# A change to a kernel

A Trainium2 kernel in raw Bass. Each change is traced through the code before it is run; then its result is given, and at the end why.

## The inputs

The reference program's inputs, by name, type and shape:

~~~text
L0_attn_x: float32 [1, 4096, 256]
L0_attn_w_in_local: float32 [768, 256]
L0_attn_b_in_local: float32 [768]
L0_attn_w_out_local: float32 [256, 256]
L0_attn_b_out_local: float32 [256]
L0_attn_w_in_global: float32 [768, 256]
L0_attn_b_in_global: float32 [768]
L0_attn_w_out_global: float32 [256, 256]
L0_attn_b_out_global: float32 [256]
L0_ffn_gate_weight: float32 [32, 256]
L0_ffn_e_score_correction_bias: float32 [32]
L0_ffn_experts_gate_up: float32 [32, 256, 256]
L0_ffn_experts_down: float32 [32, 256, 128]
L0_ffn_shared_gate_w: float32 [256, 256]
L0_ffn_shared_up_w: float32 [256, 256]
L0_ffn_shared_down_w: float32 [256, 256]
~~~

## The kernel

This version passes the check below. Parts that the changes do not touch are left out, as marked.

~~~python
from contextlib import ExitStack
import numpy as np
import concourse.bass as bass
from concourse import mybir
F32 = mybir.dt.float32
I32 = mybir.dt.int32
U32 = mybir.dt.uint32
ALU = mybir.AluOpType
ACT = mybir.ActivationFunctionType
X_AXIS = mybir.AxisListType.X
P = 128
D = 256
KC = D // P
T = 4096
NT = T // P
E = 32
I = 128
SI = 256
TOPK = 6
NG = 8
GS = E // NG
TOPG = 4
SCALE = 2.5
HALF = 0.5
SEG = 64
NSEG = T // SEG
HL, HDL = 8, 32
HG, HDG = 4, 64
EPS = 1e-5
ROW = D + 2 * E
COL_W, COL_DEST = D, D + E
CAP = T + P
DUMMY = E * CAP
NOWHERE = 2 * T * TOPK
NB = 224
MAGIC = 0x5F3759DF
def positive(eng, sem, value):
    if isinstance(value, int) and value <= 0:
        return
    eng.wait_ge(sem, value)
def by_pairs(eng, n, body):
    body(0, 0)
    body(1, 1)
    with eng.Fori(1, n // 2) as pair:
        body(pair * 2, 0)
        body(pair * 2 + 1, 1)
def visits(i, r, n, per):
    return per * (i // n) if isinstance(i, int) else i * (per // n) - (per // n) * r
def exists(i):
    return not isinstance(i, int) or 0 <= i < NT
def pair_exists(p):
    return not isinstance(p, int) or 0 <= p < NT // 2
def pairs_by_two(eng, body, last):
    body(0, 0)
    body(1, 1)
    with eng.Fori(1, NT // 4 - 1) as g:
        body(g * 2, 0)
        body(g * 2 + 1, 1)
    for p in range(NT // 2 - 2, last):
        body(p, p % 2)
class Steps:
    def __init__(self, eng, sem):
        self.eng, self.sem, self.base, self.n = eng, sem, 0, 0
    def rebase(self, base):
        self.base, self.n = base, 0
    def did(self, ins):
        ins.then_inc(self.sem, 1)
        self.n += 1
    def sync(self):
        self.eng.wait_ge(self.sem, self.base + self.n)
    def then(self, ins):
        self.did(ins)
        self.sync()
    def then_alone(self, ins, passed):
        self.then(ins)
        self.eng.sem_inc(passed, 1)
def build(nc, x_in, gate_t, gate_bias, wgu_in, wdn_in, wsg_in, wsu_in, wsd_in,
          wi_l, bi_l, wo_l, bo_l, wi_g, bi_g, wo_g, bo_g, out):
    ctx = ExitStack()
    with ctx:
        def sb(name, shape, dt=F32):
            return ctx.enter_context(nc.sbuf_tensor(name, shape, dt))
        def sem(name):
            return ctx.enter_context(nc.semaphore(name))
        rows_dram = nc.dram_tensor("dispatch_rows", [DUMMY + P, ROW], F32).ap()
        answers_dram = nc.dram_tensor("answers", [T * TOPK, D], F32).ap()
        xnt_dram = nc.dram_tensor("normed_transposed", [NT, P, D], F32).ap()
        wgu = sb("wgu", [P, KC, E * 2 * I])
        wdn = sb("wdn", [P, E * D])
        wsgu = sb("wsgu", [P, KC, 2 * SI])
        wsd = sb("wsd", [P, SI // P, D])
        wgate = sb("wgate", [P, KC, E])
        wil = sb("wil", [P, KC, 3 * D])
        wol = sb("wol", [P, KC, D])
        wig = sb("wig", [P, KC, 3 * D])
        wog = sb("wog", [P, KC, D])
        bil = sb("bil", [P, 3 * KC])
        big = sb("big", [P, 3 * KC])
        bout = sb("bout", [P, 2, D])
        gbias = sb("gbias", [P, E])
        ident = sb("ident", [P, P])
        ones = sb("ones", [P, P])
        before = sb("before", [P, P])
        seg_mean = sb("seg_mean", [P, 2])
        iota_e = sb("iota_e", [P, E])
        iota_cap = sb("iota_cap", [P, E])
        iota_thr = sb("iota_thr", [P, E])
        iota_blk = sb("iota_blk", [P, 2])
        tok6 = sb("tok6", [P, NT])
        magic = sb("magic", [P, 1])
        padt = sb("padt", [P, ROW])
        xres = sb("xres", [P, NT, D])
        mv = sb("mv", [P, NT, 2])
        rstd = sb("rstd", [P, NT])
        newt = sb("newt", [P, 3, NT])
        stats = sb("stats", [P, 6])
        mv4 = sb("mv4", [P, 4, 2])
        stats4 = sb("stats4", [P, 4, 6])
        rstd4 = sb("rstd4", [P, 4])
        xnt = sb("xnt", [P, 2, D])
        ex = sb("ex", [P, 2, E])
        sc = sb("sc", [P, 2, E])
# ... lines 123 to 129 left out
        ti8 = sb("ti8", [P, 2, 8], U32)
        oh = sb("oh", [P, 2, TOPK, E])
        ohs = sb("ohs", [P, 2, TOPK, E])
        msk = sb("msk", [P, 2, E])
        nth = sb("nth", [P, 2, E])
# ... lines 135 to 138 left out
        base = sb("base", [P, E])
# ... lines 140 to 146 left out
        rows = blk
# ... lines 148 to 155 left out
        didx = sb("didx", [P, 4], I32)
        ans = sb("ans", [P, 2, TOPK * D])
        HALF_ANS = TOPK // 2 * D
        red = [[sb("red", [P, D])[:], hb[:].rearrange("p j i -> p (j i)")],
# ... lines 160 to 164 left out
        diag = ssg[:].rearrange("p j (a b) -> p (j a) b", a=2)
        flat = ans[:].rearrange("p j n -> p (j n)")
        cmp_ = flat[:, 0:E * E].rearrange("p (e j) -> p e j", e=E)
        at = [0]
        def share(*shape):
            n = int(np.prod(shape))
            v = flat[:, at[0]:at[0] + n]
            at[0] += n
            if len(shape) == 2:
                v = v.rearrange("p (a b) -> p a b", a=shape[0])
            return v
        xn2 = share(D)
        xn2t = share(D)
        qkt = share(4, P)
        ssub = share(HL, SEG)
        pt = share(HL, P)
        osb = share(D)
        ot = share(D)
        vv = sb("vv", [P, 2, D])
        smax = sb("smax", [P, HL])
        nmax = sb("nmax", [P, HL])
        psum_ = sb("psum_", [P, HL])
        prob = sb("prob", [P, HL, P])
        rden = sb("rden", [P, HL])
        selt = sb("selt", [NSEG, P])
        glob = sb("glob", [NSEG, D])
        bvb = hsh[:].rearrange("p j s -> p (j s)")[:, 0:2 * KC * NSEG].rearrange("p (k s) -> p k s", k=2 * KC)
        ps = ctx.enter_context(nc.psum_tensor("ps", [P, 8, 512], F32))
        ld_x = [sem(f"ld_x{k}") for k in range(3)]
        ld_gate = sem("ld_gate")
        ld_small = sem("ld_small")
        ld_exp = sem("ld_exp")
        consts = sem("consts")
        vstep = sem("vector_step")
        vpassed = sem("vector_passed")
        ppassed = sem("pool_passed")
        pstep = sem("pool_step")
# ... lines 202 to 240 left out
        class CombineSems:
            def __init__(self, n):
                s = lambda name: sem(f"{name}_{n}")
                self.ans = [[s(f"cb_ans{half}_{j}") for j in range(2)] for half in range(2)]
                self.xs = [s(f"cb_xs{q}") for q in range(4)]
                self.gu = s("cb_gu")
                self.sg = s("cb_sg")
                self.h = s("cb_h")
                self.d = s("cb_d")
                self.red = [s("cb_red0"), s("cb_red1")]
                self.part = s("cb_part")
                self.sum = s("cb_sum")
                self.out = s("cb_out")
        R = [RouteSems(n) for n in range(2)]
        X = [ExpertSems(n) for n in range(2)]
        C = [CombineSems(n) for n in range(2)]
        m_xn = sem("mean_xn")
        m_mm = sem("mean_mm")
        g_v = sem("glob_vector")
        g_p = sem("glob_tensor")
        g_a = sem("glob_scalar")
        a_xn = sem("at_xn")
        a_xt = sem("at_xt")
        a_xts = sem("at_xts")
        a_qk = sem("at_qk")
        a_qks = sem("at_qks")
        a_v = sem("at_v")
        a_vs = sem("at_vs")
        a_s = sem("at_s")
        a_max = sem("at_max")
        a_ex = sem("at_ex")
        a_pr = sem("at_prob")
        a_pt = sem("at_pt")
        a_pts = sem("at_pts")
        a_o = sem("at_o")
        a_ots = sem("at_ots")
        a_sel = sem("at_sel")
        a_out = sem("at_out")
        a_x2 = sem("at_x2")
        N_SMALL = 16 * 12
        X_PIECES = (0, 4, 8, NT)
        def load_inputs(sp):
            x_tiles = x_in.rearrange("b (n p) d -> p (b n) d", p=P)
            for k in range(3):
                sp.dma_start(xres[:, X_PIECES[k]:X_PIECES[k + 1], :],
                             x_tiles[:, X_PIECES[k]:X_PIECES[k + 1], :]).then_inc(ld_x[k], 16)
                if k == 0:
                    sp.dma_start(wgate[:], gate_t.rearrange("(c p) e -> p c e", p=P)).then_inc(ld_gate, 16)
                    sp.dma_start(gbias[:], gate_bias.rearrange("(a e) -> a e", a=1).to_broadcast([P, E])
                                 ).then_inc(ld_gate, 16)
        def load_dense(sp):
# ... lines 292 to 299 left out
            for k, b in enumerate((bo_l, bo_g)):
                sp.dma_start(bout[:, k, :], b.rearrange("(a d) -> a d", a=1).to_broadcast([P, D])
                             ).then_inc(ld_small, 16)
            sp.wait_ge(consts, N_CONST)
            sp.dma_start(rows_dram[DUMMY:DUMMY + P, :], padt[:]).then_inc(ld_small, 16)
        def load_experts(sp, p):
            assert E == NT
            sp.dma_start(wdn[:, bass.ds(p * (2 * D), 2 * D)], wdn_in[:, bass.ds(p * (2 * D), 2 * D)]
                         ).then_inc(ld_exp, 16)
            for c in range(KC):
                part = bass.ds(p * (4 * I), 4 * I)
                sp.dma_start(wgu[:, c, part], wgu_in[c][:, part]).then_inc(ld_exp, 16)
        def sp_route(sp, s, more=None):
            def store(i, j):
                sp.wait_ge(s.xts, i + 1)
                sp.dma_start(xnt_dram[bass.ds(i, 1)].rearrange("a p d -> (a p) d"),
                             xnt[:, j, :]).then_inc(s.store[j], 16)
            def pair(p):
                for j in range(2):
                    store(p * 2 + j, j)
                if more:
                    more(p)
# ... lines 322 to 324 left out
        def pad_experts(eng, r, s, half):
            eng.wait_ge(r.ends, 1)
            with eng.Fori(0, E // 2) as k:
                first = eng.value_load(ptab[0:1, bass.ds(k * 2 + half, 1)], min_val=0, max_val=DUMMY - P)
                eng.dma_start(rows_dram[bass.ds(first, P), :], padt[:]).then_inc(s.pad[half], 16)
        def sp_experts(sp, r, s):
            sp.wait_ge(s.tab, 1)
            for q in range(4):
                sp.wait_ge(r.scat[q], 16 * TOPK * (NT // 4))
            for j in range(2):
                sp.wait_ge(s.pad[j], 16 * (E // 2))
            sp.wait_ge(ld_small, N_SMALL)
            def body(g, peeled):
                for q in range(4):
                    n = g * 4 + q
                    first = sp.value_load(itab[0:1, bass.ds(n + 2 * P, 1)], min_val=0, max_val=DUMMY)
                    if not peeled:
                        sp.wait_ge(s.tx, n - 3)
                        sp.wait_ge(s.pick, n * 2 - 6)
                    sp.dma_start(blk[:, q, :], rows_dram[bass.ds(first, P), :]).then_inc(s.ld[q], 16)
            body(0, True)
            with sp.Fori(1, NB // 4) as g:
                body(g, False)
        def sp_combine(sp, x, s, r, last):
            for q in range(4):
                sp.wait_ge(x.scat[q], 16 * (NB // 4))
            for j in range(2):
                sp.wait_ge(r.store[j], 16 * (NT // 2))
            ans_v = answers_dram.rearrange("(n p k) d -> n p (k d)", p=P, k=TOPK)
            def load_tokens(i, q):
                sp.dma_start(xs[:, q, :], xnt_dram[bass.ds(i, 1)].rearrange("a p d -> (a p) d")
                             ).then_inc(s.xs[q], 16)
            def load_answers(i, j):
                for half in range(2):
                    positive(sp, s.red[half], i - 1)
                    part = slice(half * HALF_ANS, (half + 1) * HALF_ANS)
                    sp.dma_start(ans[:, j, part], ans_v[bass.ds(i, 1)][:, :, part].rearrange("a p d -> (a p) d")
                                 ).then_inc(s.ans[half][j], 16)
            for q in range(4):
                load_tokens(q, q)
            for q in range(2):
                load_answers(q, q % 2)
            with sp.Fori(0, NT // 4 - 1) as g:
                for q in range(4):
                    i = g * 4 + (q + 4)
                    sp.wait_ge(s.gu, i - 3)
                    load_tokens(i, q)
                    load_answers(i - 2, q % 2)
            for q in range(2, 4):
                load_answers(NT - 4 + q, q % 2)
        def make_consts(pool):
            st = Steps(pool, pstep)
            st.did(pool.memset(ones[:], 1.0))
            st.did(pool.memset(sel[:, 2, :], 0.0))
            st.did(pool.memset(padt[:, 0:COL_DEST], 0.0))
            st.did(pool.memset(padt[:, COL_DEST:ROW], float(NOWHERE)))
            st.did(pool.memset(prob[:], 0.0))
            st.did(pool.memset(seg_mean[:], 1.0 / SEG))
            st.sync()
            pool.affine_select(out=ident[:], in_=ones[:], compare_op=ALU.is_equal, fill=0.0, base=0,
                               pattern=[[-1, P]], channel_multiplier=1).then_inc(consts, 1)
            pool.affine_select(out=before[:], in_=ones[:], compare_op=ALU.is_gt, fill=0.0, base=0,
                               pattern=[[1, P]], channel_multiplier=-1).then_inc(consts, 1)
            st.then(pool.affine_select(out=seg_mean[:, 0:1], in_=seg_mean[:, 0:1], compare_op=ALU.is_gt,
                                       fill=0.0, base=SEG, pattern=[[0, 1]], channel_multiplier=-1))
            pool.affine_select(out=seg_mean[:, 1:2], in_=seg_mean[:, 1:2], compare_op=ALU.is_ge,
                               fill=0.0, base=-SEG, pattern=[[0, 1]], channel_multiplier=1).then_inc(consts, 1)
            def iota(dst, pattern, first, mul):
                pool.iota(dst, pattern=pattern, base=first, channel_multiplier=mul,
                          allow_small_or_imprecise_dtypes=True).then_inc(consts, 1)
            iota(iota_e[:], [[1, E]], 0, 0)
            iota(iota_cap[:], [[CAP, E]], 0, 0)
            iota(iota_thr[:], [[P, E]], 0, 0)
            iota(iota_blk[:], [[P, 2]], 0, 1)
            iota(tok6[:], [[TOPK * P, NT]], -1, TOPK)
            iota(magic[:], [[0, 1]], MAGIC, 0)
        N_CONST = 9
        def pool_route(pool, s):
            def body(g, q0):
                p = g * 2 + q0 // 2
                pool.wait_ge(s.slots, p + 1)
                pool.wait_ge(s.rx, p + 1)
                pool.sem_inc(s.take, 1)
                for q in (q0, q0 + 1):
                    for k in range(TOPK):
                        pool.indirect_dma_start(
                            out=rows_dram, out_offset=bass.IndirectOffsetOnAxis(ap=idx[:, q, k:k + 1], axis=0),
                            in_=rows[:, q, :], in_offset=None).then_inc(s.scat[q], 16)
            with pool.Fori(0, NT // 4) as g:
                body(g, 0)
                body(g, 2)
        def pool_experts(pool, s):
            with pool.Fori(0, NB // 4) as g:
                for q in range(4):
                    pool.wait_ge(s.y, g * 4 + (q + 1))
                    pool.sem_inc(s.take, 1)
                    pool.indirect_dma_start(
                        out=answers_dram, out_offset=bass.IndirectOffsetOnAxis(ap=didx[:, q:q + 1], axis=0),
                        in_=yb[:, q, :], in_offset=None, bounds_check=T * TOPK - 1,
                        oob_is_err=False).then_inc(s.scat[q], 16)
        def pool_combine(pool, s):
            def body(i, j):
                for half in range(2):
                    pool.wait_ge(s.red[half], i + 1)
                    if half == 1:
                        pool.wait_ge(s.part, i * 2 + 1)
                    pool.sem_inc(ppassed, 1)
                    pool.tensor_tensor(xtile(i), xtile(i), red[half][j], ALU.add).then_inc(s.part, 1)
            by_pairs(pool, NT, body)
        QK, HD, VO, RT = 4, 5, 6, 7
        T2, OUT = 0, HD
        RK_ATTEND = 1
        AFTER_S = P
        LG0, RK0 = 2 * P, 2 * P + 2 * E
        def mm(out_, lhs, rhs, start=True, stop=True):
            return nc.tensor.matmul(out_, lhs, rhs, start=start, stop=stop)
        def pe_route_t(pe, s, i, q):
            pe.wait_ge(s.xn, i + 1)
            positive(pe, s.xts, i)
            for c in range(KC):
                m = pe.transpose(ps[:, RT, c * P:(c + 1) * P], xn[:, q, c * P:(c + 1) * P], ident[:])
            m.then_inc(s.xt, 1)
        def pe_route_lg(pe, s, i, q):
            pe.wait_ge(s.xts, i + 1)
            j = q % 2
            for c in range(KC):
                m = mm(ps[:, RT, LG0 + j * E:LG0 + (j + 1) * E], xnt[:, j, c * P:(c + 1) * P], wgate[:, c, :],
                       start=(c == 0), stop=(c == KC - 1))
            if j == 1:
                m.then_inc(s.lg, 1)
        def pe_route_rk(pe, s, p, bank):
            pe.wait_ge(s.sel, p + 1)
            rk = lambda k, n: ps[:, bank, RK0 + k * E:RK0 + (k + n) * E]
            mm(rk(0, 3), before[:], sel[:], stop=False)
            mm(rk(1, 2), ones[:], sel[:, 0:1, :].to_broadcast([P, 2, E]), start=False, stop=False)
            mm(rk(2, 1), ones[:], sel[:, 1, :], start=False).then_inc(s.rk, 1)
        def pe_route(pe, s):
            def transposed(p, k):
                if pair_exists(p):
                    for t in range(2):
                        if t == 0:
                            positive(pe, s.ex, p)
                        pe_route_t(pe, s, p * 2 + t, 2 * k + t)
                        pe_route_lg(pe, s, p * 2 + t, 2 * k + t)
            def body(p, k):
                transposed(p + 1, 1 - k)
                positive(pe, s.rkr, p)
                pe_route_rk(pe, s, p, VO)
            transposed(0, 0)
            pairs_by_two(pe, body, NT // 2)
        def pe_table(pe, s):
            pe.wait_ge(s.cnt, 1)
            for k in range(4):
                m = mm(ps[:, 0, k * P:(k + 1) * P], ones[:], diag[:, k, :])
            m.then_inc(s.bc, 1)
        TX, GU, HT, DN = 0, 2, 4, 6
        def pe_experts(pe, s):
# ... lines 482 to 489 left out
            def tx(n, q):
                pe.wait_ge(s.ld[q], 16 * (n // 4 + 1) if isinstance(n, int) else n * 4 + (16 - 4 * q))
                for c in range(KC):
                    m = pe.transpose(ps[:, TX + q % 2, c * P:(c + 1) * P], blk[:, q, c * P:(c + 1) * P], ident[:])
                m.then_inc(s.tx, 1)
            def step(n, q, first=False, m=None):
# ... lines 496 to 508 left out
                if m is None or n >= 2:
# ... lines 510 to 513 left out
                    positive(pe, s.y, n - 3)
                    mm(ps[:, DN + j, 0:D], hbt[:, j, :], wdn[:, bass.ds(e2 * D, D)]).then_inc(s.d, 1)
                if m is None or 1 <= n < NB + 1:
                    pe.wait_ge(s.h, n)
                    pe.transpose(ps[:, HT + 1 - j, 0:P], hb[:, 1 - j, :], ident[:]).then_inc(s.ht, 1)
                if m is None or n + 2 < NB:
                    tx(n + 2, (q + 2) % 4)
# ... lines 521 to 523 left out
        def pe_experts_run(pe, s):
            step = pe_experts(pe, s)
            for n in range(4):
                step(n, n % 4, m=0)
            with pe.Fori(1, NB // 4 - 1) as g:
                for q in range(4):
                    step(g * 4 + q, q)
            for n in range(NB - 4, NB + 2):
                step(n, n % 4, m=0)
        def pe_combine(pe, s):
            def gate_up(i, q):
                pe.wait_ge(s.xs[q], 16 * (i // 4 + 1) if isinstance(i, int) else i * 4 + (16 - 4 * q))
                for k in range(4):
                    for c in range(KC):
                        m = mm(ps[:, q % 2, k * P:(k + 1) * P], wsgu[:, c, k * P:(k + 1) * P],
                               xs[:, q, c * P:(c + 1) * P], start=(c == 0), stop=(c == KC - 1))
                m.then_inc(s.gu, 1)
            def down(i, q):
                j = q % 2
                pe.wait_ge(s.h, i + 1)
                positive(pe, s.sum, i - 3)
                for c in range(SI // P):
                    m = mm(ps[:, 2 + q, 0:D], hsh[:, j, c * P:(c + 1) * P], wsd[:, c, :],
                           start=(c == 0), stop=(c == SI // P - 1))
                m.then_inc(s.d, 1)
            gate_up(0, 0)
            for i in range(3):
                gate_up(i + 1, i + 1)
                down(i, i)
            with pe.Fori(1, NT // 4) as g:
                for q in range(4):
                    gate_up(g * 4 + q, q)
                    down(g * 4 + (q - 1), (q + 3) % 4)
            down(NT - 1, 3)
        def pe_means(pe):
            def body(i, j):
                pe.wait_ge(m_xn, i + 1)
                for c in range(KC):
                    m = mm(ps[:, 0, bass.ds(c * NSEG + 2 * i, 2)], rows[:, j, c * P:(c + 1) * P], seg_mean[:])
                m.then_inc(m_mm, 1)
            by_pairs(pe, NT, body)
        def pe_global(pe):
            pe.wait_ge(g_v, 1)
            xg = lambda c: xn2t[:, c * NSEG:(c + 1) * NSEG]
            for m_ in range(4):
                for c in range(KC):
                    m = mm(ps[:, 1, m_ * NSEG:(m_ + 1) * NSEG], wig[:, c, m_ * P:(m_ + 1) * P], xg(c),
                           start=(c == 0), stop=(c == KC - 1))
            m.then_inc(g_p, 1)
            for c in range(KC):
                m = mm(ps[0:NSEG, 2, 0:D], xg(c), wig[:, c, 2 * D:3 * D], start=(c == 0), stop=(c == KC - 1))
            m.then_inc(g_p, 1)
            pe.wait_ge(g_v, 2)
            for h in range(HG):
                r, c = HDG * (h % 2), h // 2
                m = mm(ps[0:NSEG, 3 + h % 2, c * NSEG:(c + 1) * NSEG], qkt[r:r + HDG, c, 0:NSEG],
                       qkt[r:r + HDG, 2 + c, 0:NSEG])
            m.then_inc(g_p, 1)
            pe.wait_ge(g_a, 2)
            for h in range(HG):
                m = pe.transpose(ps[0:NSEG, 5, h * NSEG:(h + 1) * NSEG], ssub[0:NSEG, h, :],
                                 ident[0:NSEG, 0:NSEG])
            m.then_inc(g_p, 1)
            pe.wait_ge(g_v, 4)
            for h in range(HG):
                m = mm(ps[0:NSEG, 6, h * HDG:(h + 1) * HDG], pt[0:NSEG, h, 0:NSEG],
                       osb[0:NSEG, h * HDG:(h + 1) * HDG])
            m.then_inc(g_p, 1)
            pe.wait_ge(g_v, 5)
            for c in range(KC):
                m = pe.transpose(ps[:, 7, c * NSEG:(c + 1) * NSEG], red[0][0][0:NSEG, c * P:(c + 1) * P],
                                 ident[0:NSEG, 0:NSEG])
            m.then_inc(g_p, 1)
            pe.wait_ge(g_v, 6)
            for c in range(KC):
                mm(ps[0:NSEG, 0, 0:D], ot[:, c * NSEG:(c + 1) * NSEG], wog[:, c, :], start=(c == 0), stop=False)
                mm(ps[0:NSEG, 0, 0:D], bvb[:, c, :], wol[:, c, :], start=False, stop=False)
                m = mm(ps[0:NSEG, 0, 0:D], bvb[:, KC + c, :], wog[:, c, :], start=False, stop=(c == KC - 1))
            m.then_inc(g_p, 1)
        def pe_qk(pe, i):
            pe.wait_ge(a_xts, i + 1)
            positive(pe, a_pts, i - 1)
            for q in range(4):
                for c in range(KC):
                    m = mm(ps[:, QK, q * P:(q + 1) * P], wil[:, c, q * P:(q + 1) * P],
                           xn2t[:, c * P:(c + 1) * P], start=(c == 0), stop=(c == KC - 1))
            m.then_inc(a_qk, 1)
        def pe_v(pe, i):
            positive(pe, a_vs, i)
            for c in range(KC):
                m = mm(ps[:, VO, 0:D], xn2t[:, c * P:(c + 1) * P], wil[:, c, 2 * D:3 * D],
                       start=(c == 0), stop=(c == KC - 1))
            m.then_inc(a_v, 1)
        def pe_t2(pe, i):
            pe.wait_ge(a_xn, i + 1)
            positive(pe, a_ex, i - 1)
            positive(pe, a_xts, i)
            for c in range(KC):
                m = pe.transpose(ps[:, T2, AFTER_S + c * P:AFTER_S + (c + 1) * P],
                                 xn2[:, c * P:(c + 1) * P], ident[:])
            m.then_inc(a_xt, 1)
        def pe_out(pe, i):
            pe.wait_ge(a_ots, i + 1)
            for c in range(KC):
                mm(ps[:, OUT, D:2 * D], ot[:, c * P:(c + 1) * P], wol[:, c, :],
                   start=(c == 0), stop=False)
            pe.wait_ge(a_sel, i + 1)
            mm(ps[:, OUT, D:2 * D], selt[:], glob[:], start=False, stop=True).then_inc(a_out, 1)
        def pe_mix(pe, i, j):
            pe.wait_ge(a_pts, i + 1)
            pe.wait_ge(a_vs, i + 1)
            for c in range(KC):
                for r in range(4):
                    h = 4 * c + r
                    m = mm(ps[HDL * r:HDL * (r + 1), HD, c * P:(c + 1) * P],
                           vv[:, j, h * HDL:(h + 1) * HDL], pt[:, h, :])
            m.then_inc(a_o, 1)
        def pe_attend(pe, i, j, between):
            def turn(place):
                if place in between:
                    between[place]()
# ... lines 645 to 677 left out
            def body(p, k):
                def first():
                    if pair_exists(p - 2):
                        pe.wait_ge(s.ex, p - 1)
                    pe_route_t(pe, s, p * 2 - 2, 2 * (1 - k))
                def ranks():
                    if pair_exists(p - 2):
                        pe.wait_ge(a_ex, min(p * 2 + 2, NT) if isinstance(p, int) else p * 2 + 2)
                        pe_route_rk(pe, s, p - 2, RK_ATTEND)
                def second():
                    pe_route_lg(pe, s, p * 2 - 2, 2 * (1 - k))
                    pe_route_t(pe, s, p * 2 - 1, 2 * (1 - k) + 1)
                def before_prob():
                    ranks()
                    if pair_exists(p - 1):
                        second()
                odd = {}
                odd["before prob"] = before_prob
                if pair_exists(p - 1):
                    odd["after v"] = first
                    odd["last"] = lambda: pe_route_lg(pe, s, p * 2 - 1, 2 * (1 - k) + 1)
                if pair_exists(p - 3):
                    pe.wait_ge(s.rkr, p - 2)
                if pair_exists(p):
                    pe_attend(pe, p * 2, 0, {})
                    pe_attend(pe, p * 2 + 1, 1, odd)
                else:
                    if p == NT // 2:
                        pe_mix(pe, NT - 1, 1)
                        pe_out(pe, NT - 1)
                    ranks()
                    if pair_exists(p - 1):
                        first()
                        second()
                        odd["last"]()
# ... lines 713 to 717 left out
        def act_route_xt(act, s, i, q):
            j = q % 2
            act.wait_ge(s.xt, i + 1)
            positive(act, s.store[j], visits(i, j, 2, 16))
            act.copy(xnt[:, j, :], ps[:, RT, 0:D]).then_inc(s.xts, 1)
        def act_route_ex(act, s, p):
            act.wait_ge(s.lg, p + 1)
            positive(act, s.sel, p)
            act.activation(ex[:], ps[:, RT, LG0:LG0 + 2 * E].rearrange("p (t e) -> p t e", t=2),
                           ACT.Exp, scale=-1.0).then_inc(s.ex, 1)
        def act_route_rows(act, s, p, k):
            for q in (2 * k, 2 * k + 1):
                positive(act, s.scat[q], visits(p, k, 2, 16 * TOPK))
            act.wait_ge(s.xn, p * 2 + 2)
            act.copy(rows[:, 2 * k:2 * k + 2, 0:D], xn[:, 2 * k:2 * k + 2, :]).then_inc(s.rx, 1)
        def act_route(act, s):
            def transposed(p, k):
                if pair_exists(p):
                    for t in range(2):
                        act_route_xt(act, s, p * 2 + t, 2 * k + t)
                    act_route_ex(act, s, p)
            def body(p, k):
                transposed(p + 1, 1 - k)
                act_route_rows(act, s, p, k)
            transposed(0, 0)
            pairs_by_two(act, body, NT // 2)
        def act_experts(act, s):
            def xt_copy(n, j):
                act.wait_ge(s.tx, n + 1)
                positive(act, s.gu, n - 1)
                act.copy(xbt[:, j, :], ps[:, TX + j, 0:D]).then_inc(s.xt, 1)
            def step(n, j, m=None):
                if m is None or n < NB:
                    act.wait_ge(s.gu, n + 1)
                    positive(act, s.h, n - 1)
                    act.activation(sg[:, j, :], ps[:, GU + j, 0:I], ACT.Silu).then_inc(s.sg, 1)
                if m is None or n >= 1:
                    act.wait_ge(s.ht, n)
                    positive(act, s.d, n - 2)
                    act.copy(hbt[:, 1 - j, :], ps[:, HT + 1 - j, 0:P]).then_inc(s.hts, 1)
                if m is None or n + 2 < NB:
                    xt_copy(n + 2, j)
            xt_copy(0, 0)
            xt_copy(1, 1)
            step(0, 0, m=0)
            step(1, 1, m=0)
            step(2, 0, m=0)
            step(3, 1, m=0)
            with act.Fori(2, NB // 2 - 1) as pair:
                step(pair * 2, 0)
                step(pair * 2 + 1, 1)
            for n in range(NB - 2, NB + 1):
                step(n, n % 2, m=0)
        def act_combine(act, s):
            def body(i, j):
                act.wait_ge(s.gu, i + 1)
                positive(act, s.h, i - 1)
                act.activation(ssg[:, j, :], ps[:, j, 0:SI], ACT.Silu).then_inc(s.sg, 1)
            by_pairs(act, NT, body)
        def act_global(act):
            act.wait_ge(g_p, 2)
            act.copy(osb[0:NSEG, :], ps[0:NSEG, 2, 0:D]).then_inc(g_a, 1)
            act.wait_ge(g_v, 3)
            act.activation(ssub[0:NSEG, 0:HG, :], ssub[0:NSEG, HG:2 * HG, :], ACT.Exp,
                           scale=float(HDG) ** -0.5).then_inc(g_a, 1)
        def act_v(act, i, j):
            act.wait_ge(a_v, i + 1)
            positive(act, a_o, i - 1)
            act.copy(vv[:, j, :], ps[:, VO, 0:D]).then_inc(a_vs, 1)
        def act_qk(act, i):
            act.wait_ge(a_qk, i + 1)
            positive(act, a_s, i)
            for m_ in range(2 * KC):
                a = act.activation(qkt[:, m_, :], ps[:, QK, m_ * P:(m_ + 1) * P], ACT.Identity,
                                   bias=bil[:, m_:m_ + 1])
            a.then_inc(a_qks, 1)
        def act_heads(act, i):
            act.wait_ge(a_o, i + 1)
            positive(act, a_out, i)
            act.copy(ot, ps[:, HD, 0:D]).then_inc(a_ots, 1)
            act.copy(selt[:].rearrange("s (g t) -> s g t", g=2),
                     ident[0:NSEG, bass.ds(i * 2, 2)].unsqueeze(2).to_broadcast([NSEG, 2, SEG])
                     ).then_inc(a_sel, 1)
        def act_xt(act, i):
            act.wait_ge(a_xt, i + 1)
            positive(act, a_v, i)
            act.copy(xn2t, ps[:, T2, AFTER_S:AFTER_S + D]).then_inc(a_xts, 1)
        def act_prob(act, i):
            act.wait_ge(a_pt, i + 1)
            positive(act, a_o, i)
            act.copy(pt, ps[:, QK:QK + 2, :].rearrange("p b (h q) -> p (b h) q", h=4)).then_inc(a_pts, 1)
        def act_attend(act, i, j, between):
            def turn(place):
                if place in between:
                    between[place]()
# ... lines 813 to 832 left out
            def body(p, k):
                even, odd = {}, {}
                if pair_exists(p - 2):
                    even["first"] = lambda: act_route_ex(act, s, p - 2)
                if pair_exists(p - 1):
                    odd["after v"] = lambda: act_route_xt(act, s, p * 2 - 2, 2 * (1 - k))
                def last():
                    if pair_exists(p - 1):
                        act_route_xt(act, s, p * 2 - 1, 2 * (1 - k) + 1)
                    if pair_exists(p - 2):
                        act_route_rows(act, s, p - 2, k)
                odd["last"] = last
                if pair_exists(p):
                    act_attend(act, p * 2, 0, even)
                    act_attend(act, p * 2 + 1, 1, odd)
                else:
                    act_route_ex(act, s, p - 2)
                    if p == NT // 2:
                        act_prob(act, NT - 1)
                        act_heads(act, NT - 1)
                        for t in range(2):
                            act_route_xt(act, s, p * 2 - 2 + t, 2 * (1 - k) + t)
                    act_route_rows(act, s, p - 2, k)
# ... lines 856 to 860 left out
        def inverse_root(st, var, y, a, b, steps=3):
            v = nc.vector
            st.then(v.tensor_scalar(a, var, EPS, None, ALU.add))
            st.then(v.tensor_scalar(b.bitcast(I32), a.bitcast(I32), 1, None, ALU.arith_shift_right))
            st.then(v.tensor_scalar(y.bitcast(I32), b.bitcast(I32), -1.0, float(MAGIC), ALU.mult, ALU.add))
            newton(st, y, a, b, steps)
        def newton(st, y, a, b, steps):
            v = nc.vector
            for _ in range(steps):
                st.then(v.tensor_tensor(b, y, y, ALU.mult))
                st.then(v.scalar_tensor_tensor(out=b, in0=b, scalar=-0.5, in1=a, op0=ALU.mult, op1=ALU.mult))
                st.then(v.scalar_tensor_tensor(out=y, in0=b, scalar=1.5, in1=y, op0=ALU.add, op1=ALU.mult))
        def tile_stats(v, st, i):
            st.then_alone(v.bn_stats(stats[:], xres[:, bass.ds(i, 1), :].rearrange("p a d -> p (a d)")), vpassed)
            st.then(v.bn_aggr(mv1[:], stats[:]))
        def xtile(i):
            return xres[:, bass.ds(i, 1), :].rearrange("p a d -> p (a d)")
        def mean_of(i):
            return mv[:, bass.ds(i, 1), 0:1].rearrange("p a b -> p (a b)")
        def v_statistics(v, st, i, n, steps=3):
            st.sync()
            v.sem_inc(vpassed, 1)
            for t in range(n):
                st.did(v.bn_stats(stats4[:, t, :], xtile(i + t)))
            st.sync()
            v.sem_inc(vpassed, 1)
            for t in range(n):
                st.did(v.bn_aggr(mv4[:, t, :], stats4[:, t, :]))
            st.sync()
            inverse_root(st, mv4[:, 0:n, 1], rstd4[:, 0:n], newt[:, 0, 0:n], newt[:, 1, 0:n],
                         steps)
        def v_norm(v, s, p, k, at):
            positive(v, s.xt, p * 2 - 2)
            positive(v, s.rx, p - 1)
            for t in range(2):
                v.tensor_scalar(xn[:, 2 * k + t, :], xtile(p * 2 + t), mv4[:, at + t, 0:1],
                                rstd4[:, at + t:at + t + 1], ALU.subtract, ALU.mult).then_inc(s.xn, 1)
        def v_route_groups(v, st, s, p):
            def both(f):
                st.sync()
                v.sem_inc(vpassed, 1)
                for t in range(2):
                    st.did(f(t))
# ... lines 904 to 919 left out
            def both(f):
                st.sync()
                v.sem_inc(vpassed, 1)
                for t in range(2):
                    st.did(f(t))
# ... lines 925 to 931 left out
        def v_route_ranks(v, st, s, p, bank):
            v.wait_ge(s.rk, p + 1)
            last = isinstance(p, int) and p == NT // 2 - 1
            st.then(v.tensor_tensor(slot[:], ps[:, bank, RK0:RK0 + 2 * E].rearrange("p (t e) -> p t e", t=2),
                                    base[:].unsqueeze(1).to_broadcast([P, 2, E]), ALU.add))
            v.tensor_tensor(base[:], ps[:, bank, RK0 + 2 * E:RK0 + 3 * E], base[:], ALU.add).then_inc(s.rkr, 1)
            if last:
                v.wait_ge(s.rkr, p + 1)
                v.tensor_copy(ptab[:], base[0:1, :]).then_inc(s.ends, 1)
        def v_route_weights(v, st, s, p, k):
            two = slice(2 * k, 2 * k + 2)
# ... lines 943 to 959 left out
        def v_route_slots(v, st, s, p, k):
            v.wait_ge(s.rkr, p + 1)
            st.then(v.tensor_tensor(ohs[:], oh[:], slot[:].unsqueeze(2).to_broadcast([P, 2, TOPK, E]), ALU.mult))
            with nc.allow_low_precision(reason="one whole number and zeros"):
                v.tensor_reduce(idx[:, 2 * k:2 * k + 2, 0:TOPK], ohs[:], X_AXIS, ALU.add).then_inc(s.slots, 1)
        def v_pairs(v, st, body, last, steps):
            body(0, 0)
            body(1, 1)
            start = st.base + st.n
            with v.Fori(1, NT // 4 - 1) as g:
                st.rebase(g * steps + (start - steps))
                for k in range(2):
                    body(g * 2 + k, k)
                assert st.n == steps, (st.n, steps)
            st.rebase(start + (NT // 4 - 2) * steps)
            for p in range(NT // 2 - 2, last):
                body(p, p % 2)
        ROUTE_STEPS = 27
        def v_route(v, st, s):
            st.then(v.tensor_copy(base[:], iota_cap[:]))
            def statistics(p):
                if pair_exists(p):
                    v_statistics(v, st, p * 2, 4)
            def body(p, k):
                if pair_exists(p + 1):
                    v_norm(v, s, p + 1, 1 - k, 2 - 2 * k)
                v_route_groups(v, st, s, p)
                v_route_six(v, st, s, p)
                v_route_ranks(v, st, s, p, VO)
                v_route_weights(v, st, s, p, k)
                v_route_slots(v, st, s, p, k)
                if isinstance(p, int) and p < 2:
                    v.wait_ge(ld_x[p + 1], 16)
                if k == 0:
                    statistics(p + 2)
# ... lines 995 to 1026 left out
        def v_experts(v, st, s):
            start = st.base + st.n
            st.rebase(start)
            def pick(n, q):
                v.wait_ge(s.ld[q], 16 * (n // 4 + 1) if isinstance(n, int) else n * 4 + (16 - 4 * q))
                positive(v, s.pick, n * 2)
                positive(v, s.h, n - 3)
                for k, (col, out_) in enumerate(((COL_W, wcol), (COL_DEST, dcol))):
                    v.scalar_tensor_tensor(
                        out=picked[:, k, :], in0=iota_e[:], scalar=etab[:, bass.ds(n, 1)],
                        in1=blk[:, q, col:col + E], op0=ALU.is_equal, op1=ALU.mult,
                        accum_out=out_[:, q:q + 1]).then_inc(s.pick, 1)
            def step(n, q, m=None):
                j = q % 2
# ... lines 1041 to 1069 left out
        def v_combine(v, st, s, last):
            def hidden(i, j):
                v.wait_ge(s.sg, i + 1)
                positive(v, s.d, i - 1)
                v.tensor_tensor(hsh[:, j, :], ssg[:, j, :], ps[:, j, SI:2 * SI], ALU.mult).then_inc(s.h, 1)
            def stats_of(i):
                v.wait_ge(s.sum, i + 1)
                st.sync()
                v.sem_inc(vpassed, 1)
                st.did(v.bn_stats(stats[:], xtile(i)))
            def finish_stats(i, q):
                st.did(v.bn_aggr(mv4[:, q, :], stats[:]))
                if q == 3:
                    st.sync()
                    st.did(v.tensor_copy(mv[:, bass.ds(i - 3, 4), :], mv4[:]))
            def final(i, q):
                v.wait_ge(s.part, i * 2 + 2)
                v.wait_ge(s.d, i + 1)
                v.scalar_tensor_tensor(out=xtile(i), in0=ps[:, 2 + q, 0:D], scalar=HALF, in1=xtile(i),
                                       op0=ALU.mult, op1=ALU.add).then_inc(s.sum, 1)
            def body(i, q):
                j = q % 2
                if exists(i + 1):
                    hidden(i + 1, 1 - j)
                stats_now = not last and exists(i - 2)
                if stats_now:
                    stats_of(i - 2)
                for half in range(2):
                    v.wait_ge(s.ans[half][j], 16 + visits(i, j, 2, 16))
                    positive(v, s.part, i * 2 - 3 + half)
                    part = ans[:, j, half * HALF_ANS:(half + 1) * HALF_ANS]
                    v.tensor_reduce(red[half][j], part.rearrange("p (k d) -> p d k", k=TOPK // 2),
                                    X_AXIS, ALU.add).then_inc(s.red[half], 1)
                if stats_now:
                    st.sync()
                    v.sem_inc(vpassed, 1)
                    finish_stats(i - 2, (q + 2) % 4)
                if exists(i - 1):
                    final(i - 1, (q + 3) % 4)
            hidden(0, 0)
            for i in range(4):
                body(i, i)
            start = st.base + st.n
            four = 0 if last else 2 * 4 + 1
            with v.Fori(1, NT // 4 - 1) as g:
                st.rebase(g * four + (start - four))
                for q in range(4):
                    body(g * 4 + q, q)
                assert st.n == four
            st.rebase(start + (NT // 4 - 2) * four)
            for q in range(4):
                body(NT - 4 + q, q)
            final(NT - 1, 3)
            if not last:
                for i in range(NT - 2, NT):
                    stats_of(i)
                    st.sync()
                    v.sem_inc(vpassed, 1)
                    finish_stats(i, i % 4)
        def v_means(v, st):
            st.sync()
            inverse_root(st, mv[:, :, 1], rstd[:], newt[:, 0, :], newt[:, 1, :])
            def body(i, j):
                positive(v, m_mm, i - 1)
                v.tensor_scalar(rows[:, j, 0:D], xtile(i), mean_of(i), rstd[:, bass.ds(i, 1)],
                                ALU.subtract, ALU.mult).then_inc(m_xn, 1)
            by_pairs(v, NT, body)
        def v_global(v, st):
            v.wait_ge(m_mm, NT)
            for k, b in enumerate((bil, big)):
                for c in range(KC):
                    st.did(v.tensor_copy(bvb[:, k * KC + c, :],
                                         b[:, 2 * KC + c:2 * KC + c + 1].to_broadcast([P, NSEG])))
            st.then(v.tensor_copy(xn2t[:, 0:KC * NSEG], ps[:, 0, 0:KC * NSEG]))
            v.sem_inc(g_v, 1)
            v.wait_ge(g_p, 2)
            v.tensor_tensor(qkt[:, :, 0:NSEG], ps[:, 1, 0:4 * NSEG].rearrange("p (m t) -> p m t", m=4),
                            big[:, 0:4].unsqueeze(2).to_broadcast([P, 4, NSEG]), ALU.add).then_inc(g_v, 1)
            v.wait_ge(g_p, 3)
            sview = ps[0:NSEG, 3:5, 0:2 * NSEG].rearrange("p r (c k) -> p r c k", c=2)
            mview = smax[0:NSEG, 0:HG].rearrange("p (c r) -> p r c", c=2)
            st.then(v.tensor_reduce(mview, sview, X_AXIS, ALU.max))
            v.tensor_tensor(ssub[0:NSEG, HG:2 * HG, :].rearrange("p (c r) k -> p r c k", c=2), sview,
                            mview.unsqueeze(3).to_broadcast([NSEG, 2, 2, NSEG]), ALU.subtract).then_inc(g_v, 1)
            v.wait_ge(g_a, 2)
            st.then(v.tensor_reduce(smax[0:NSEG, 0:HG], ssub[0:NSEG, 0:HG, :], X_AXIS, ALU.add))
            st.then(v.reciprocal(rden[0:NSEG, 0:HG], smax[0:NSEG, 0:HG]))
            v.wait_ge(g_p, 4)
            v.tensor_copy(pt[0:NSEG, 0:HG, 0:NSEG],
                          ps[0:NSEG, 5, 0:HG * NSEG].rearrange("p (h q) -> p h q", h=HG)).then_inc(g_v, 1)
            v.wait_ge(g_p, 5)
            v.tensor_tensor(red[0][0][0:NSEG, :].rearrange("p (h d) -> p h d", h=HG),
                            ps[0:NSEG, 6, 0:D].rearrange("p (h d) -> p h d", h=HG),
                            rden[0:NSEG, 0:HG].unsqueeze(2).to_broadcast([NSEG, HG, HDG]),
                            ALU.mult).then_inc(g_v, 1)
            v.wait_ge(g_p, 6)
            v.tensor_copy(ot[:, 0:KC * NSEG], ps[:, 7, 0:KC * NSEG]).then_inc(g_v, 1)
            v.wait_ge(g_p, 7)
            st.then(v.tensor_tensor(glob[:], ps[0:NSEG, 0, 0:D], bout[0:NSEG, 0, :], ALU.add))
            v.tensor_tensor(glob[:], glob[:], bout[0:NSEG, 1, :], ALU.add).then_inc(g_v, 1)
        def v_xn2(v, i):
            positive(v, a_xt, i)
            v.tensor_scalar(xn2, xtile(i), mean_of(i), rstd[:, bass.ds(i, 1)],
                            ALU.subtract, ALU.mult).then_inc(a_xn, 1)
        def v_out(v, i):
            v.wait_ge(a_out, i + 1)
            v.tensor_tensor(xtile(i), ps[:, OUT, D:2 * D], xtile(i), ALU.add).then_inc(a_x2, 1)
        def v_attend(v, st, i, between):
            def turn(place):
                if place in between:
                    between[place]()
# ... lines 1181 to 1201 left out
            def body(p, k):
                even, odd = {}, {}
                def statistics():
                    v.wait_ge(a_x2, p * 2)
                    v_statistics(v, st, p * 2 - 2, 2, 1)
                def normed():
                    st.sync()
                    newton(st, rstd4[:, 0:2], newt[:, 0, 0:2], newt[:, 1, 0:2], 2)
                    v_norm(v, s, p - 1, 1 - k, 0)
                if pair_exists(p - 1):
                    even["last"] = statistics
                if pair_exists(p - 2):
                    even["after max"] = lambda: v_route_groups(v, st, s, p - 2)
                    odd["after prob"] = lambda: v_route_ranks(v, st, s, p - 2, RK_ATTEND)
                    def slots():
                        v_route_weights(v, st, s, p - 2, k)
                        v_route_slots(v, st, s, p - 2, k)
                    odd["last"] = slots
                def middle():
                    if pair_exists(p - 1):
                        normed()
                    if pair_exists(p - 2):
                        v_route_six(v, st, s, p - 2)
                odd["after max"] = middle
                if pair_exists(p):
                    v_attend(v, st, p * 2, even)
                    v_attend(v, st, p * 2 + 1, odd)
                else:
                    v_route_groups(v, st, s, p - 2)
                    v_route_six(v, st, s, p - 2)
                    if p == NT // 2:
                        v_out(v, NT - 1)
                        statistics()
                        normed()
                    v_route_ranks(v, st, s, p - 2, RK_ATTEND)
                    v_route_weights(v, st, s, p - 2, k)
                    v_route_slots(v, st, s, p - 2, k)
# ... lines 1239 to 1247 left out
            def more(p):
                if isinstance(p, int):
                    load_dense(sp)
                load_experts(sp, p)
# ... lines 1252 to 1260 left out
        def _(pool):
            make_consts(pool)
            pool_route(pool, R[0])
            pool_experts(pool, X[0])
            pool_combine(pool, C[0])
            pool_route(pool, R[1])
            pool_experts(pool, X[1])
            pool_combine(pool, C[1])
        @block.tensor
        def _(pe):
            pe.wait_ge(consts, N_CONST)
            pe.wait_ge(ld_gate, 32)
            pe_route(pe, R[0])
# ... lines 1274 to 1285 left out
        def _(act):
            act.wait_ge(consts, N_CONST)
            act_route(act, R[0])
            pad_experts(act, R[0], X[0], 1)
# ... lines 1290 to 1305 left out
        def _(v):
            st = Steps(v, vstep)
            v.wait_ge(consts, N_CONST)
            v_route(v, st, R[0])
            v_table(v, st, R[0], X[0])
# ... lines 1311 to 1319 left out
def kernel(L0_attn_x, L0_attn_w_in_local, L0_attn_b_in_local, L0_attn_w_out_local, L0_attn_b_out_local,
# ... lines 1321 to 1345 left out
    args = [nc.dram_tensor(n, a.shape, F32, kind="ExternalInput").ap() for n, a in arrays.items()]
    args.append(nc.dram_tensor("out", L0_attn_x.shape, F32, kind="ExternalOutput").ap())
# ... lines 1348 to 1351 left out
~~~

## The check

Each version is built for the chip and then run in the instruction-level simulator with its race detector on. The run must end, and the outputs must be finite and agree with the reference within bounds. A version can fail by a data race, a semaphore race, a deadlock, NaN or inf, wrong values, a read of memory that it has not written, or a refusal by the build. The simulator fills memory that was never written with NaN and refuses most reads of bytes that still belong to an earlier tile.

## Change 1, to the kernel above

~~~diff
--- before.py
+++ after.py
@@ -101,7 +101,7 @@
         ident = sb("ident", [P, P])
         ones = sb("ones", [P, P])
         before = sb("before", [P, P])
-        seg_mean = sb("seg_mean", [P, 2])
+        seg_mean = sb("seg_mean", [P, 4, 8])
         iota_e = sb("iota_e", [P, E])
         iota_cap = sb("iota_cap", [P, E])
         iota_thr = sb("iota_thr", [P, E])
@@ -180,6 +180,7 @@
         pt = share(HL, P)
         osb = share(D)
         ot = share(D)
+        means = flat[:, TOPK * D * 2 - 2 * 4 * D:]
         vv = sb("vv", [P, 2, D])
         smax = sb("smax", [P, HL])
         nmax = sb("nmax", [P, HL])
@@ -256,6 +257,9 @@
         C = [CombineSems(n) for n in range(2)]
         m_xn = sem("mean_xn")
         m_mm = sem("mean_mm")
+        m_passed = sem("mean_passed")
+        m_sb = sem("mean_sb")
+        m_t = sem("mean_t")
         g_v = sem("glob_vector")
         g_p = sem("glob_tensor")
         g_a = sem("glob_scalar")
@@ -379,16 +383,16 @@
             st.did(pool.memset(padt[:, 0:COL_DEST], 0.0))
             st.did(pool.memset(padt[:, COL_DEST:ROW], float(NOWHERE)))
             st.did(pool.memset(prob[:], 0.0))
-            st.did(pool.memset(seg_mean[:], 1.0 / SEG))
+            st.did(pool.memset(seg_mean[:], 0.0))
             st.sync()
             pool.affine_select(out=ident[:], in_=ones[:], compare_op=ALU.is_equal, fill=0.0, base=0,
                                pattern=[[-1, P]], channel_multiplier=1).then_inc(consts, 1)
             pool.affine_select(out=before[:], in_=ones[:], compare_op=ALU.is_gt, fill=0.0, base=0,
                                pattern=[[1, P]], channel_multiplier=-1).then_inc(consts, 1)
-            st.then(pool.affine_select(out=seg_mean[:, 0:1], in_=seg_mean[:, 0:1], compare_op=ALU.is_gt,
-                                       fill=0.0, base=SEG, pattern=[[0, 1]], channel_multiplier=-1))
-            pool.affine_select(out=seg_mean[:, 1:2], in_=seg_mean[:, 1:2], compare_op=ALU.is_ge,
-                               fill=0.0, base=-SEG, pattern=[[0, 1]], channel_multiplier=1).then_inc(consts, 1)
+            for q in range(4):
+                for g in range(2):
+                    st.then(pool.memset(seg_mean[g * SEG:(g + 1) * SEG, q, 2 * q + g:2 * q + g + 1], 1.0 / SEG))
+            pool.sem_inc(consts, 1)
             def iota(dst, pattern, first, mul):
                 pool.iota(dst, pattern=pattern, base=first, channel_multiplier=mul,
                           allow_small_or_imprecise_dtypes=True).then_inc(consts, 1)
@@ -556,12 +560,19 @@
                     down(g * 4 + (q - 1), (q + 3) % 4)
             down(NT - 1, 3)
         def pe_means(pe):
-            def body(i, j):
-                pe.wait_ge(m_xn, i + 1)
-                for c in range(KC):
-                    m = mm(ps[:, 0, bass.ds(c * NSEG + 2 * i, 2)], rows[:, j, c * P:(c + 1) * P], seg_mean[:])
-                m.then_inc(m_mm, 1)
-            by_pairs(pe, NT, body)
+            out_ = ps[:].rearrange("p b n -> p (b n)")
+            with pe.Fori(0, NT // 4) as g:
+                for q in range(4):
+                    pe.wait_ge(m_xn, g * 4 + (q + 1))
+                    pe.sem_inc(m_passed, 1)
+                    mm(out_[0:8, bass.ds(g * D, D)], seg_mean[:, q, :], rows[:, q, 0:D],
+                       start=(q == 0), stop=(q == 3)).then_inc(m_mm, 1)
+            pe.wait_ge(m_sb, 2)
+            for c in range(KC):
+                for g in range(NT // 4):
+                    m = pe.transpose(ps[:, 4, c * NSEG + 8 * g:c * NSEG + 8 * (g + 1)],
+                                     means[0:8, g * D + c * P:g * D + (c + 1) * P], ident[0:8, 0:8])
+            m.then_inc(m_t, 1)
         def pe_global(pe):
             pe.wait_ge(g_v, 1)
             xg = lambda c: xn2t[:, c * NSEG:(c + 1) * NSEG]
@@ -775,6 +786,8 @@
                 act.activation(ssg[:, j, :], ps[:, j, 0:SI], ACT.Silu).then_inc(s.sg, 1)
             by_pairs(act, NT, body)
         def act_global(act):
+            act.wait_ge(m_mm, NT)
+            act.copy(means[0:8, 4 * D:8 * D].rearrange("p (b n) -> p b n", b=2), ps[0:8, 2:4, :]).then_inc(m_sb, 1)
             act.wait_ge(g_p, 2)
             act.copy(osb[0:NSEG, :], ps[0:NSEG, 2, 0:D]).then_inc(g_a, 1)
             act.wait_ge(g_v, 3)
@@ -1129,18 +1142,24 @@
         def v_means(v, st):
             st.sync()
             inverse_root(st, mv[:, :, 1], rstd[:], newt[:, 0, :], newt[:, 1, :])
-            def body(i, j):
-                positive(v, m_mm, i - 1)
-                v.tensor_scalar(rows[:, j, 0:D], xtile(i), mean_of(i), rstd[:, bass.ds(i, 1)],
+            def body(i, q):
+                positive(v, m_mm, i - 3)
+                v.tensor_scalar(rows[:, q, 0:D], xtile(i), mean_of(i), rstd[:, bass.ds(i, 1)],
                                 ALU.subtract, ALU.mult).then_inc(m_xn, 1)
-            by_pairs(v, NT, body)
+            for q in range(4):
+                body(q, q)
+            with v.Fori(1, NT // 4) as g:
+                for q in range(4):
+                    body(g * 4 + q, q)
         def v_global(v, st):
             v.wait_ge(m_mm, NT)
+            v.tensor_copy(means[0:8, 0:4 * D].rearrange("p (b n) -> p b n", b=2), ps[0:8, 0:2, :]).then_inc(m_sb, 1)
             for k, b in enumerate((bil, big)):
                 for c in range(KC):
                     st.did(v.tensor_copy(bvb[:, k * KC + c, :],
                                          b[:, 2 * KC + c:2 * KC + c + 1].to_broadcast([P, NSEG])))
-            st.then(v.tensor_copy(xn2t[:, 0:KC * NSEG], ps[:, 0, 0:KC * NSEG]))
+            v.wait_ge(m_t, 1)
+            st.then(v.tensor_copy(xn2t[:, 0:KC * NSEG], ps[:, 4, 0:KC * NSEG]))
             v.sem_inc(g_v, 1)
             v.wait_ge(g_p, 2)
             v.tensor_tensor(qkt[:, :, 0:NSEG], ps[:, 1, 0:4 * NSEG].rearrange("p (m t) -> p m t", m=4),
~~~

### Trace

1. The hunks in order.
 - `seg_mean` goes from `[P, 2]` to `[P, 4, 8]`, 120 more bytes per partition.
 - `means` is a new view, `flat[:, TOPK*D*2 - 2*4*D:]`.
 - Semaphores `m_passed`, `m_sb` and `m_t` are new.
 - `make_consts` zeroes `seg_mean`, does eight memsets, then `sem_inc(consts, 1)`.
 - `pe_means` accumulates four tiles per group into `out_[0:8, g*D ...]` (banks 0-3), then transposes `means` into bank 4.
 - `act_global` first copies banks 2-3 into `means`.
 - `v_means` uses four `rows` slots.
 - `v_global` copies banks 0-1 into `means`, waits `m_t`, and reads bank 4 instead of bank 0.

2. Constants. Does `consts` still reach 9? `ident` and `before` give 2, `sem_inc` gives 1, and six iotas give 6, so 9 in all. The `sem_inc` is run by the sequencer, which could overtake engine work, but each memset is a `st.then`, which waits for its completion on `pstep` first. The zero fill is covered by the earlier `st.sync()`. The printed waits on `consts` all ask for `N_CONST`, so the mixed increments cannot satisfy one early.

3. Contents of `seg_mean`. For q=0: partitions 0-63 column 0 and 64-127 column 1 hold 1/64. For q=3: columns 6 and 7. The operands start at partitions 0 and 64 and span 64. Column 2q+g stands for segment 2i+g of tile i=4G+q, hence segment 8G+2q+g.

4. Matmul shapes. Stationary `seg_mean[:, q, :]` is [128, 8], moving `rows[:, q, 0:D]` is [128, 256], output [8, 256]. Group 0 writes columns 0-255 (bank 0), group 1 256-511 (bank 0), group 3 768-1023 (bank 1), group 7 1792-2047 (bank 3). None crosses a bank.

5. Written bits. Does group 1's `start` destroy group 0 in bank 0? The Trainium skill's PSUM page says a first matmul clears bits over the bank, not data, and harms only a group still open. Group 0's four matmuls are all issued before group 1's first, and matmuls complete in program order. Group 0 is closed, and its data remains.

6. `rows` slots. `rows = blk`, which other code indexes with q to 3, so slots 2 and 3 exist. Tile i overwrites the slot of tile i-4, whose matmul raises `m_mm` to i-3; `positive(v, m_mm, i - 3)` asks for that. Trips: i=0..3 no wait; i=4 waits 1; i=17 waits 14; i=31 waits 28. PE waits `m_xn` at g*4+q+1: 1, 18, 32. Vector can be four ahead, and PE needs only the next tile, so no cycle. One increment per tile gives `m_mm` = 32 = NT; the old code also gave one per tile.

7. First writes to slots 2 and 3. Could expert work still use them? The last expert transposes of blocks 222 and 223 lie before PE's combine work, and `final` waits `s.d`, which comes later on PE. The picks read columns from `COL_W` = D on, which the new writes to `0:D` miss, and they waited for the loads. Later route writes on ScalarE follow its new wait `m_mm >= NT`, after every `rows` read by PE.

8. Banks 1-3, newly written by `pe_means`. Combine used banks 0-1 for gate/up and 2-5 for down. ScalarE's Silu reads are covered by `v.wait_ge(s.sg, i + 1)` in `hidden`; Vector's down reads are in `final`, and `stats_of(NT-1)` waits `s.sum` 32 when `last` is false. The first `m_xn` comes after all that on Vector, provided the left-out block bodies run combine, then means, as the data demands. Bank 4 was combine's q=2 output and is freed the same way.

9. Extent of `means`. `flat` has 2*1536 = 3072 elements; the view starts at 1024 and has 2048, exactly eight groups of 256. Shares: xn2 0-255, xn2t 256-511, qkt 512-1023, ssub 1024-1535, pt 1536-2559, osb 2560-2815, ot 2816-3071. So `means` overlays ssub, pt, osb and ot, and misses xn2t and qkt.

10. Is the overlay safe? Before: `ans` loads were waited for by Vector and reduced by it; ScalarE's write at 2048-3071 follows `m_mm` 32, hence `m_xn`, hence those reductions. Vector's write follows its own reads and the same wait. After: the first overlapping write is osb by ScalarE, behind `g_p >= 2`, which PE raises after the `means` transposes. ssub and pt come later still, after `g_p` 3 and 4, and ot after 6.

11. The copies. Vector moves `ps[0:8, 0:2, :]` to [8, 2, 512]; ScalarE moves `ps[0:8, 2:4, :]` to the other half. Both are fp32 PSUM reads to SBUF from partition 0. They run together but on banks 0-1 against 2-3, so there is no bank collision. Both wait for `m_mm >= NT`, when PE has no write left until `m_sb`.

12. `m_sb` has two incrementing engines. Could 2 be met by one of them? Each increments once, and the wait is for 2, so both copies are required. Vector then issues its `bvb` copies and waits `m_t`; PE waits only `m_sb`; ScalarE waits `g_p` 2 after its copy. No circular wait arises. `m_passed` is never waited for in the printed lines.

13. Transposes. Input `means[0:8, g*D + c*P ...]` is [8, 128], identity `ident[0:8, 0:8]`, output [128, 8] at column c*64+8g; for c=1, g=7 that is 120-127. All 128 columns are written. Column c*64 + 8g + r is segment 8g+r, as step 3 needs, matching the old layout c*NSEG + 2i + half. These transposes do not accumulate, so repeated starts in bank 4 are harmless.

14. Reuse in `pe_global`. Its bank 1 and bank 2 writes follow PE's `m_sb` wait. The h odd writes to bank 4 wait `g_v` 2, after Vector's bank 4 read was synchronised by `st.then` and `g_v` 1. Bank 0's final output is later. `g_v` keeps its count, as the new copies use `m_sb`, and the `st` count is unaltered.

15. Space. Growth is 120 bytes and three semaphores; left-out allocations prevent a total.

16. Weighing. No fault was found. The riskiest access is the `means` overlay on ssub, pt, osb and ot, closed by PE's transposes preceding its `g_p` increments and by `act.wait_ge(g_p, 2)`. Next is the reuse of banks 1-3, closed by `m_xn` and `pe.wait_ge(m_sb, 2)`. The forecast is a pass, with residual doubt over the left-out call order and allocation total.

Verdict before the run: it passes the check (chance of passing: 88 in 100).

### Result

The version passed the check.

## Why change 1 passed

A near version failed with a data race:

~~~text
RaceCondition: Serialization hazard (Pool instruction with Q7 core 4 writing SBUF partitions 64-79 then Pool instruction with Q7 core 0 writing SBUF partitions 64-79): the earlier instruction is Pool instruction #13 and engine Pool is only synchronized with Pool instructions through #10 when the current instruction issues; two Q7 cores both reading, or both writing, the same 16 SBUF partitions at the same time can corrupt data and hang the Pool engine (seen on trn2 hardware). Make the Pool engine wait for the earlier instruction's completion before it issues the current one.
Earlier instruction:
[cut]
~~~

From that version to this one:

~~~diff
--- before.py
+++ after.py
@@ -258,4 +258,5 @@
         m_xn = sem("mean_xn")
         m_mm = sem("mean_mm")
+        m_passed = sem("mean_passed")
         m_sb = sem("mean_sb")
         m_t = sem("mean_t")
@@ -391,6 +392,5 @@
             for q in range(4):
                 for g in range(2):
-                    st.did(pool.memset(seg_mean[g * SEG:(g + 1) * SEG, q, 2 * q + g:2 * q + g + 1], 1.0 / SEG))
-            st.sync()
+                    st.then(pool.memset(seg_mean[g * SEG:(g + 1) * SEG, q, 2 * q + g:2 * q + g + 1], 1.0 / SEG))
             pool.sem_inc(consts, 1)
             def iota(dst, pattern, first, mul):
@@ -565,4 +565,5 @@
                 for q in range(4):
                     pe.wait_ge(m_xn, g * 4 + (q + 1))
+                    pe.sem_inc(m_passed, 1)
                     mm(out_[0:8, bass.ds(g * D, D)], seg_mean[:, q, :], rows[:, q, 0:D],
                        start=(q == 0), stop=(q == 3)).then_inc(m_mm, 1)
~~~

The tight place is `make_consts`. The new memsets on `seg_mean[g * SEG:(g + 1) * SEG, ...]` with g=1 start at partition 64, so Q7 core 0 serves partitions 64-79. The `affine_select` calls that write `ident` and `before` start at partition 0, and there core 4 serves 64-79. They only increment `consts`, and Pool waits for neither directly.

The message states the deciding rule: two Q7 cores must not both write the same 16 partitions without a wait for the earlier instruction. In the near version all eight memsets used `st.did`, with `st.sync()` only after the last. The first g=1 memset could therefore overtake an `affine_select`. The earlier instruction, #13, is likely the one writing `before`; a g=0 memset covers only partitions 0-63, so it has no core 4 write at 64-79.

Here `st.then` makes Pool wait after every memset. Before the first g=1 memset, Pool has waited for the g=0 memset. By the skill's GPSIMD page, an instruction completes only when all eight cores have signalled, and each core finishes its share of one instruction before starting the next, so both `affine_select` calls are over. The later g=0/g=1 alternations and the iotas are separated in the same way. The old kernel started every printed operand of these instructions at partition 0.

On a chip. No chip run of this version is shown, and a pass in the simulator leaves that open.

The trace in hindsight. The forecast was right, but its reasons only partly reach the real risk. Step 2 quoted the deciding construct, "each memset is a `st.then`", yet used it only to order `sem_inc(consts, 1)`. Step 3 noted starts "at partitions 0 and 64" and did not ask which Q7 core serves them. Step 16 ranked the `means` overlay as riskiest; the near run broke in the constants instead. The recounts agree: `consts` 9, `m_mm` 32, shares ending at 3071, `seg_mean` growth 120 bytes. Step 8 rested on the left-out order of the block bodies and step 15 on left-out allocations; the pass settles both for the simulator and the build. What `pe.sem_inc(m_passed, 1)` is for is not shown by either run.

To carry over. When Pool instructions on a partition range starting at 64 are added after ones starting at 0, map each to its Q7 cores and check that Pool waits for the earlier instructions before a different core writes the same 16 partitions.
